# A change to a kernel

A Trainium2 kernel in raw Bass. Each change is traced through the code before it is run; then its result is given, and at the end why.

## The inputs

From the reference program:

~~~python
kernel_name = 'mk_hybrid_d1_jaxref_r4_208a9e'
~~~

The reference program's inputs, by name, type and shape:

~~~text
L0_attn_a_x: float32 [4, 2048, 256]
L0_attn_a_w_qkv: float32 [256, 768]
L0_attn_a_w_proj: float32 [256, 256]
L0_attn_a_b_proj: float32 [256]
L0_attn_b_Wq: float32 [256, 256]
L0_attn_b_Wk: float32 [256, 256]
L0_attn_b_Wv: float32 [256, 256]
L0_attn_b_Wo: float32 [256, 256]
L0_ffn_CB: float32 [256, 256]
L0_ffn_SCB: float32 [256]
L0_ffn_bias: float32 [256]
~~~

## The kernel

This version passes the check below. Parts that the changes do not touch are left out, as marked.

~~~python
from contextlib import ExitStack, contextmanager
import numpy as np
import concourse.bass as bass
from concourse import mybir
F32 = mybir.dt.float32
BF16 = mybir.dt.bfloat16
ALU = mybir.AluOpType
ACT = mybir.ActivationFunctionType
AX = mybir.AxisListType.X
P = 128
B, S, C = 4, 2048, 256
H, D = 16, 16
HG = 4
NG = H // HG
STEPS = B * NG
KC = C // P
QG = 4
GW = S // QG
TG = GW // P
NT = S // P
WIN = 32
WQ = 64
# ... lines 23 to 28 stand in the diff
NEG = -1e30
LOWEST = -3e38
EPS = 1e-5
BUFS = 3
LOOPS = (STEPS - 1) // BUFS
Q_BLOCKS = [(0, 2, 0), (0, 2, 2), (2, 1, 4), (0, 1, 5)]
K_BLOCKS = [(0, 1, 0), (0, 1, 1), (1, 1, 2), (1, 1, 3), (0, 1, 4), (2, 1, 5)]
ROW_LOADS = len(Q_BLOCKS) + len(K_BLOCKS)
# ... lines 37 to 45 stand in the diff
    causal_q[:, GW - P:] = causal_kq.T
    kk = np.arange(P + 2 * WIN)[None, :]
    qq = np.arange(P)[:, None]
    mid = (kk - qq >= 0) & (kk - qq <= 2 * WIN)
    first, last = mid & (kk >= WIN), mid & (kk < P + WIN)
# ... lines 51 to 54 left out
    mid = (k - qq >= 0) & (k - qq <= 2 * WIN)
    first, last = mid & (k >= WIN), mid & (k < P - WIN)
# ... lines 57 to 60 left out
    idx = np.arange(S, dtype=f)
    scale = (f(1.0) / (np.power(f(10000.0), np.arange(0, D, 2, dtype=f) / f(D)) + np.finfo(f).eps)).astype(f)
# ... lines 63 to 69 stand in the diff
    def __init__(self, nc, ctx, first_sem, tag):
        self.nc, self.ctx, self.first_sem, self.tag, self.sems = nc, ctx, first_sem, tag, []
    def sb(self, name, shape, dt=F32):
        return self.ctx.enter_context(self.nc.sbuf_tensor(f"{self.tag}_{name}", shape, dt))
    def ps(self, name, shape):
        return self.ctx.enter_context(self.nc.psum_tensor(f"{self.tag}_{name}", shape, F32))
    def sem(self, name):
        s = self.ctx.enter_context(self.nc.semaphore(f"{self.tag}_{name}", num=self.first_sem + len(self.sems)))
        self.sems.append(s)
        return s
# ... lines 80 to 84 left out
def setup_phase(nc, dram, con, w):
    with ExitStack() as ctx:
# ... lines 87 to 90 left out
        turned = [m.ps(f"turned{k}", [P, 512]) for k in range(KC)]
        with nc.Block() as block:
# ... lines 93 to 112 left out
                dve.tensor_copy(w["ident_b"][:], w["ident"][:]).then_inc(done, 1)
                for k in range(KC):
                    dve.wait_ge(cb_turned, k + 1)
                    dve.tensor_copy(w["ffn"][:, k, :], turned[k][:, 0:C]).then_inc(done, 1)
            @block.tensor
            def _(pe):
                pe.wait_ge(loaded, 16 * 11)
                pe.wait_ge(cb_scaled, KC)
                for k in range(KC):
                    for n in range(KC):
                        last = pe.transpose(turned[k][:, n * P:(n + 1) * P], cb[:, n, k * P:(k + 1) * P], w["ident"][:])
# ... lines 124 to 130 stand in the diff
        X = m.sb("X", [P, NT, C])
        stats = m.sb("stats", [P, TG, 6])
# ... lines 133 to 136 left out
        xn = m.sb("xn", [P, 2, TG, C])
        t_bank = [m.ps(f"t_bank{k}", [P, GW]) for k in range(KC)]
        y_bank = [m.ps(f"y_bank{k}", [P, 2, C]) for k in range(2)]
        x_in = [m.sem(f"x_in{g}") for g in range(QG)]
        x_out = m.sem("x_out")
        consts_in, power_set = m.sem("consts_in"), m.sem("power_set")
        stats_done, mv_done, var_done, rstd_done = (m.sem(n) for n in ("stats_done", "mv_done", "var_done", "rstd_done"))
# ... lines 144 to 166 stand in the diff
                v_pairs = [[(WQ * u, u) for u in (2 * p, 2 * p + 1)] for p in range(NW // 2)]
                ready = lambda g: [p for p in range(NW // 2) if min(QG - 1, (WQ * (2 * p + 1) + P - PAD - 1) // GW) == g]
# ... lines 169 to 190 left out
        def slots():
            for t in range(QG + len(stages) - 1):
                for n in reversed(range(len(stages))):
                    if 0 <= t - n < QG:
# ... lines 195 to 201 stand in the diff
                n += per.get(s, 0)
                if (s, gg) == (stage, g):
                    return n
        def biased_by(stage, g):
# ... lines 206 to 211 stand in the diff
                with nc.Block() as block:
                    yield b, block
                m.barrier_and_clear()
        with batches() as (b, block):
            @block.sync
            def _(sp):
                x_src, x_dst = src(b), dst(b) if dst else None
# ... lines 219 to 226 stand in the diff
                    if stage in ("project", "ffn"):
                        n_y += 2
                    if dst and stage == last_add:
                        sp.wait_ge(y_added, n_y)
# ... lines 231 to 259 stand in the diff
                for stage, g in slots():
                    tiles = range(g * TG, (g + 1) * TG)
# ... lines 262 to 272 left out
                    if stage in norms:
# ... lines 274 to 277 left out
                        if n_norm:
                            dve.wait_ge(rstd_done, n_norm)
                        for i, t in enumerate(tiles):
                            dve.bn_stats(stats[:, i, :], X[:, t, :]).then_inc(stats_done, 1)
                        dve.wait_ge(stats_done, TG * (n_norm + 1))
                        for i in range(TG):
                            dve.bn_aggr(mv[:, i, :], stats[:, i, :]).then_inc(mv_done, 1)
# ... lines 285 to 319 stand in the diff
            def _(pool):
                n_norm = 0
# ... lines 322 to 328 left out
                for stage, g in slots():
                    if stage in norms:
# ... lines 331 to 337 left out
                        if stage == "norm_f":
                            pool.wait_ge(xn_done, TG * n_norm)
                            for t in range(g * TG, (g + 1) * TG):
                                last = pool.tensor_tensor(X[:, t, :], X[:, t, :], w["b_ffn"][:], ALU.add)
                            last.then_inc(biased, 1)
                    if stage == "qkv":
# ... lines 344 to 362 stand in the diff
                            else:
                                out = xT_q[:, k, PAD + g * GW:PAD + (g + 1) * GW]
                            act.activation(out, t_bank[k][:], ACT.Copy).then_inc(turned_out, 1)
                            n_turn += 1
# ... lines 367 to 394 stand in the diff
                            values(p)
            @block.tensor
            def _(pe):
                n_norm = n_turn = n_y = n_qk = n_v = 0
                def rows_product(n, lhs, weights):
                    for i in range(2):
                        for k in range(KC):
                            last = pe.matmul(y_bank[n % 2][:, i, :], lhs(i, k), weights[:, k, :],
                                             start=(k == 0), stop=(k == KC - 1))
# ... lines 404 to 415 stand in the diff
                        for i in range(2):
                            if n_y >= 2:
                                pe.wait_ge(y_added, n_y - 1)
# ... lines 419 to 435 stand in the diff
                            nonlocal n_v
                            if n_v >= 2:
                                pe.wait_ge(v_copied, n_v - 1)
# ... lines 439 to 445 left out
                        for i in range(4):
                            if n_qk >= 2:
                                pe.wait_ge(f_done, n_qk - 1)
                            for k in range(KC):
                                last = pe.matmul(qk_bank[n_qk % 2][:], w[w_qkv][:, k, i * P:(i + 1) * P],
                                                 xT_q[:, k, PAD + g * GW:PAD + (g + 1) * GW],
# ... lines 452 to 458 stand in the diff
def attention_phase(nc, con, w, scr, tag, windows, score_scale):
    KW = P + 2 * WIN
# ... lines 461 to 465 left out
    U = len(units)
    last_unit = {g: max(u for u in range(U) if units[u][0] == g) for g in range(QG)}
# ... lines 468 to 475 left out
    jobs_at = [[i for i in range(len(jobs)) if unit_of[i] == u] for u in range(U)]
    group_jobs = [sum(1 for x in jobs if x[0] <= g) for g in range(QG)]
    max_end = [unit_of[group_jobs[g] - 1] for g in range(QG)]
    with ExitStack() as ctx:
        m = Memory(nc, ctx, w["first_sem"], tag)
        QA = m.sb("QA", [P, BUFS, HG, SP_], BF16)
        KA = m.sb("KA", [P, BUFS, HG, SP_], BF16)
        VT = NW if windows else NT
# ... lines 484 to 497 stand in the diff
            mask_q = m.sb("mask_q", [P, 3, 2 * KW], BF16)
        else:
            mask_f = m.sb("mask_f", [P, P])
            mask_k = m.sb("mask_k", [P, P], BF16)
            mask_q = m.sb("mask_q", [P, GW])
            junk = m.sb("junk", [P, 2, GW], BF16)
        s_bank = m.ps("s_bank", [P, 2, 2, GW])
        m_bank = [m.ps(f"m_bank{i}", [P, GW]) for i in range(2)]
        o_bank = m.ps("o_bank", [P, GW])
        x_bank = m.ps("x_bank", [P, GW])
        setup, set_in = m.sem("setup"), m.sem("set_in")
        qk_in = [m.sem(f"qk_in{k}") for k in range(BUFS)]
        v_in = [m.sem(f"v_in{k}") for k in range(BUFS)]
        low_kept = m.sem("low_kept")
        low_in = [[m.sem(f"low_in{k}{g}") for g in range(QG)] for k in range(BUFS)]
        out_done = [m.sem(f"out_done{i}") for i in range(2)]
        s_done, exp_done, pv_done = m.sem("s_done"), m.sem("exp_done"), m.sem("pv_done")
# ... lines 515 to 521 stand in the diff
                    src = scr["qk"][which].rearrange("o h p d s -> (o h) (p d) s")
                    src = src[bass.ds(step * HG, HG), first * D:(first + n) * D, :]
                    sp.dma_start(dst[row * D:(row + n) * D, buf, :, PAD:PAD + S],
                                 src.rearrange("j r s -> r j s")).then_inc(arrived, 16)
        def load_v(sp, step, buf, arrived):
            src = scr["v"].rearrange("b g p u c -> (b g) p u c")[bass.ds(step, 1)]
            sp.dma_start(V[:, buf].rearrange("p u j c -> p (u j c)"),
                         src.rearrange("o p u c -> (o p) (u c)")).then_inc(arrived, 16)
# ... lines 530 to 554 stand in the diff
                dve.memset(o_bank[:], 0.0).then_inc(setup, 1)
                dve.wait_ge(setup, 4)
            @block.gpsimd
            def _(pool):
                for X in (QA, KA):
                    pool.memset(X[:, :, :, 0:PAD], 0.0).then_inc(low_done, 1)
# ... lines 561 to 565 left out
        def part_of_program(steps, loads, block, exp=True, first_max=0):
            K = len(steps)
# ... lines 568 to 586 left out
            def _(sp):
                n_low = n_out = 0
                for k in range(K):
# ... lines 590 to 595 left out
                    for u in range(U + 2):
                        for g in range(QG):
                            if has_max[k] and max_end[g] + 1 == u:
# ... lines 599 to 603 left out
                                sp.dma_start(QA[ROWS:ROWS + PARTS, max_buf[k], :, PAD + g * GW:PAD + (g + 1) * GW],
                                             kept).then_inc(low_in[k][g], 16)
# ... lines 606 to 616 stand in the diff
                        sp.wait_ge(qk_in[k], 16 * ROW_LOADS)
                        sp.wait_ge(v_in[k], 16)
                    if has_max[k]:
                        for g in range(QG):
# ... lines 621 to 660 stand in the diff
                    buf = exp_buf[k]
                    pe.wait_ge(exp_done, 2 * n_pv + 2)
# ... lines 663 to 679 left out
                def maxima(k, i):
                    nonlocal n_job
                    g, j, t, c, n = jobs[i]
                    buf = max_buf[k]
                    if n_job >= 2:
                        pe.wait_ge(m_free, n_job - 1)
                    bank = m_bank[n_job % 2]
                    q_tile = lambda t: QA[0:ROWS, buf, j, PAD + t * P:PAD + (t + 1) * P]
                    if windows:
                        v = 0 if t == 0 else 2 if t == QT - 2 else 1
                        pe.matmul(bank[:, 0:n], w["ident_b"][:], mask_q[:, v, :], start=True, stop=False)
                        for x in range(2):
                            last = pe.matmul(bank[:, x * KW:(x + 1) * KW], q_tile(t + x),
                                             KA[0:ROWS, buf, j, (t + x) * P:(t + x) * P + KW], start=False, stop=(x == 1))
                    else:
                        last = pe.matmul(bank[:, 0:n], q_tile(t), KA[0:ROWS, buf, j, PAD + c * GW:PAD + c * GW + n],
                                         start=True, stop=True)
                    last.then_inc(m_done, 1)
                    n_job += 1
# ... lines 699 to 724 stand in the diff
                                pe.transpose(x_bank[0:HG * TG, 0:P], top[:, g].rearrange("p j t -> p (j t)"),
                                             w["ident"][:]).then_inc(top_turned, 1)
            @block.scalar
            def _(act):
                n_half = n_pv = 0
                for k in range(K):
                    for u in range(U + 2):
                        if exp and u < U:
                            off = units[u][3]
                            for half in range(2):
# ... lines 735 to 737 left out
                                act.activation(probs[:, n_pv % 2, 2 * half:2 * half + 2, off:GW],
                                               s_bank[:, n_half % 2, :, off:GW], ACT.Exp,
                                               scale=score_scale).then_inc(exp_done, 1)
                                n_half += 1
                            n_pv += 1
                        for g in range(QG):
                            if exp and last_unit[g] + 1 == u:
# ... lines 745 to 752 stand in the diff
                                act.wait_ge(top_turned, n + 1)
                                if n >= 1:
                                    act.wait_ge(split_2, n)
                                act.activation(low[:], x_bank[0:HG * TG, 0:P], ACT.Copy, scale=-1.0).then_inc(low_done, 1)
            @block.vector
            def _(dve):
                n_job = 0
                for k in range(K):
                    for u in range(U + 3):
                        if has_max[k] and u < U:
                            for i in jobs_at[u]:
# ... lines 764 to 778 left out
                                if group_jobs[g] == i + 1:
                                    dve.wait_ge(m_free, n_job)
                                    if k:
                                        dve.wait_ge(top_turned, (k - 1) * QG + g + 1)
                                    dve.tensor_reduce(top[:, g], part[:, :, g * TG:(g + 1) * TG, :], AX,
                                                      ALU.max).then_inc(top_done, 1)
# ... lines 785 to 794 stand in the diff
                    for u in range(U + 2):
                        for g in range(QG):
                            n = k * QG + g
                            if has_max[k] and max_end[g] + 1 == u:
                                half = low_parts[:, n % 2]
                                pool.wait_ge(low_done, n + 1)
                                if n >= 2:
                                    pool.wait_ge(low_kept, 16 * (n - 1))
                                pool.tensor_copy(half[:, 0, :], low[:]).then_inc(split_1, 1)
                                pool.wait_ge(split_1, n + 1)
                                pool.tensor_tensor(rest[:], low[:], half[:, 0, :], ALU.subtract).then_inc(split_2, 1)
                                pool.wait_ge(split_2, n + 1)
                                pool.tensor_copy(half[:, 1, :], rest[:]).then_inc(split_3, 1)
# ... lines 808 to 820 stand in the diff
                for n in range(2):
# ... lines 822 to 839 left out
def program(nc, dram, con, out):
    with ExitStack() as ctx:
        def sb(name, shape, dt=F32):
            return ctx.enter_context(nc.sbuf_tensor(name, shape, dt))
        with nc.semaphore("lowest_free") as lowest:
            first_sem = lowest.num
        w = {"first_sem": first_sem, "qkv_a": sb("qkv_a", [P, KC, 3 * C]), "qkv_b": sb("qkv_b", [P, KC, 3 * C]),
             "proj_a": sb("proj_a", [P, KC, C]), "proj_b": sb("proj_b", [P, KC, C]), "ffn": sb("ffn", [P, KC, C]),
             "b_proj": sb("b_proj", [P, C]), "b_ffn": sb("b_ffn", [P, C]),
             "ident": sb("ident", [P, P]), "ident_b": sb("ident_b", [P, P], BF16)}
        x2 = nc.dram_tensor("x2", (B, S, C), F32, kind="Internal").ap()
        qk = [nc.dram_tensor(n, (B * 2, H // 2, PARTS, D, S), BF16, kind="Internal").ap() for n in ("q_parts", "k_parts")]
# ... lines 852 to 862 stand in the diff
        attention_phase(nc, con, w, {"qk": qk, "v": v_w, "attn": attn, "low": low}, "window", True, D ** -0.5)
# ... lines 864 to 870 left out
def kernel(**inputs):
# ... lines 872 to 876 left out
    arrays, dram, con = {}, {}, {}
    for short, name in _INS.items():
        a = _np.ascontiguousarray(inputs[name])
        arrays[f"in_{short}"] = a
        dram[short] = nc.dram_tensor(f"in_{short}", a.shape, _mybir.dt.from_np(a.dtype), kind="ExternalInput").ap()
    for name, a in constants().items():
        arrays[f"const_{name}"] = a
        con[name] = nc.dram_tensor(f"const_{name}", a.shape, _mybir.dt.from_np(a.dtype), kind="ExternalInput").ap()
# ... lines 885 to 888 left out
~~~

## The check

Each version is built for the chip and then run in the instruction-level simulator with its race detector on. The run must end, and the outputs must be finite and agree with the reference within bounds. A version can fail by a data race, a semaphore race, a deadlock, NaN or inf, wrong values, a read of memory that it has not written, or a refusal by the build. The simulator fills memory that was never written with NaN and refuses most reads of bytes that still belong to an earlier tile.

## Change 1, to the kernel above

~~~diff
--- before.py
+++ after.py
@@ -23,6 +23,7 @@
 NW = S // WQ
 PAD = WIN
 SP_ = S + 2 * PAD
+RING = 4
 PARTS = 3
 ROWS = 6 * D
 VW = D + 1
@@ -37,9 +38,6 @@
 def constants():
     f = np.float32
     ident = np.eye(P, dtype=f)
-    spread = np.zeros((P, P), f)
-    for j in range(HG):
-        spread[32 * j + D, 32 * j:32 * j + 32] = 1.0
     k, q = np.arange(P)[:, None], np.arange(P)[None, :]
     causal_kq = np.where(k > q, NEG, 0.0).astype(f)
     causal_q = np.zeros((P, GW), f)
@@ -63,7 +61,7 @@
     ang = (idx[:, None] * scale[None, :]).astype(f)
     pos = np.stack([np.sin(ang), np.cos(ang)], -1).reshape(S, D).astype(f)
     pos_t = np.ascontiguousarray(np.tile(pos.T, (P // D, 1)))
-    return {"ident": ident, "spread": spread, "causal_kq": causal_kq, "causal_q": causal_q,
+    return {"ident": ident, "causal_kq": causal_kq, "causal_q": causal_q,
             "win_q": np.ascontiguousarray(win_q.reshape(P, -1)), "win_k": np.ascontiguousarray(win_k.reshape(P, -1)),
             "pos_t": pos_t}
 class Memory:
@@ -124,7 +122,7 @@
                     last.then_inc(cb_turned, 1)
         m.barrier_and_clear()
 def token_phase(nc, dram, con, w, scr, tag, src, dst, attn_in, w_proj, b_proj, has_ffn, w_qkv, pos, windows):
-    stages = (["project"] if w_proj is not None else []) + (["norm_f", "ffn"] if has_ffn else []) + (
+    stages = (["turn_a", "project"] if w_proj is not None else []) + (["norm_f", "ffn"] if has_ffn else []) + (
         ["norm_q", "qkv"] if w_qkv is not None else [])
     with ExitStack() as ctx:
         m = Memory(nc, ctx, w["first_sem"], tag)
@@ -144,23 +142,24 @@
         xn_done, turned, turned_out = m.sem("xn_done"), m.sem("turned"), m.sem("turned_out")
         y_done, y_added, biased = m.sem("y_done"), m.sem("y_added"), m.sem("biased")
         if w_proj is not None:
-            at = m.sb("at", [P, KC, S])
+            at = m.sb("at", [P, NT, C])
+            xT_a = m.sb("xT_a", [P, KC, GW])
             at_in = [m.sem(f"at_in{g}") for g in range(QG)]
         if has_ffn:
             xT_f = m.sb("xT_f", [P, KC, GW])
         if w_qkv is not None:
             xT_q = m.sb("xT_q", [P, KC, SP_])
-            F = m.sb("F", [P, 2, GW])
-            R = m.sb("R", [P, 2, GW])
-            parts = m.sb("parts", [P, 2, PARTS, GW], BF16)
-            v_rows = m.sb("v_rows", [P, 2, 2, H, VW])
+            F = m.sb("F", [P, RING, GW])
+            R = m.sb("R", [P, RING, GW])
+            parts = m.sb("parts", [P, RING, PARTS, GW], BF16)
+            v_rows = m.sb("v_rows", [P, RING, 2, H, VW])
             qk_bank = [m.ps(f"qk_bank{k}", [P, GW]) for k in range(2)]
             v_bank = [m.ps(f"v_bank{k}", [P, 2, C]) for k in range(2)]
             qk_done, f_done, hi_done, rest_done, mid_done, low_done = (
                 m.sem(n) for n in ("qk_done", "f_done", "hi_done", "rest_done", "mid_done", "low_done"))
-            parts_out = [m.sem(f"parts_out{i}") for i in range(2)]
+            parts_out = [m.sem(f"parts_out{i}") for i in range(RING)]
             v_done, v_copied = m.sem("v_done"), m.sem("v_copied")
-            v_out = [m.sem(f"v_out{i}") for i in range(2)]
+            v_out = [m.sem(f"v_out{i}") for i in range(RING)]
             if pos:
                 pos_sb = m.sb("pos", [P, S])
             if windows:
@@ -195,7 +194,7 @@
                         yield stages[n], t - n
         norms = [s for s in stages if s.startswith("norm")]
         Y = {"project": 2, "ffn": 2}
-        TURN = {"norm_f": KC, "norm_q": KC}
+        TURN = {"turn_a": KC, "norm_f": KC, "norm_q": KC}
         def upto(per, stage, g):
             n = 0
             for s, gg in slots():
@@ -206,6 +205,7 @@
             if stage == "project":
                 return g + 1
             return (QG if b_proj is not None else 0) + upto({"norm_f": 1}, "norm_f", g)
+        norm_turned = [upto(TURN, stage, g) for stage, g in slots() if stage in norms]
         @contextmanager
         def batches():
             with nc.Fori(0, B) as b:
@@ -219,8 +219,9 @@
                 for g in range(QG):
                     sp.dma_start(X[:, g * TG:(g + 1) * TG, :], x_src[:, g * TG:(g + 1) * TG, :]).then_inc(x_in[g], 16)
                     if w_proj is not None:
-                        sp.dma_start(at[:, :, g * GW:(g + 1) * GW],
-                                     attn_in(b)[:, :, g * GW:(g + 1) * GW]).then_inc(at_in[g], 16)
+                        for h in range(NG):
+                            sp.dma_start(at[:, g * TG:(g + 1) * TG, h * HG * D:(h + 1) * HG * D],
+                                         attn_in(b, h)[:, g * TG:(g + 1) * TG, :]).then_inc(at_in[g], 16)
                 n_qk = n_v = n_y = n_out = 0
                 last_add = "ffn" if has_ffn else "project"
                 for stage, g in slots():
@@ -231,29 +232,34 @@
                         sp.dma_start(x_dst[:, g * TG:(g + 1) * TG, :], X[:, g * TG:(g + 1) * TG, :]).then_inc(x_out, 16)
                         n_out += 1
                     if stage == "qkv":
-                        for which in range(2):
-                            for oc in range(2):
-                                sp.wait_ge(low_done, n_qk + 1)
-                                sp.wait_ge(mid_done, n_qk + 1)
-                                sp.wait_ge(hi_done, n_qk + 1)
-                                for part in range(PARTS):
-                                    sp.dma_start(
-                                        scr["qk"][which][b * 2 + oc, :, part, :, g * GW:(g + 1) * GW],
-                                        parts[:, n_qk % 2, part, :]).then_inc(parts_out[n_qk % 2], 16)
-                                n_qk += 1
-                        for p in ready(g):
+                        todo = list(ready(g))
+                        def store_values(p):
+                            nonlocal n_v
                             sp.wait_ge(v_copied, n_v + 1)
                             for i, (_, u) in enumerate(v_pairs[p]):
                                 sp.dma_start(scr["v"][b, :, :, u, :].rearrange("h p c -> p h c"),
-                                             v_rows[:, n_v % 2, i].rearrange("p (g j) c -> p g (j c)", g=NG)
-                                             ).then_inc(v_out[n_v % 2], 16)
+                                             v_rows[:, n_v % RING, i].rearrange("p (g j) c -> p g (j c)", g=NG)
+                                             ).then_inc(v_out[n_v % RING], 16)
                             n_v += 1
+                        for i in range(4):
+                            if todo:
+                                store_values(todo.pop(0))
+                            sp.wait_ge(low_done, n_qk + 1)
+                            sp.wait_ge(mid_done, n_qk + 1)
+                            sp.wait_ge(hi_done, n_qk + 1)
+                            for part in range(PARTS):
+                                sp.dma_start(
+                                    scr["qk"][i // 2][b * 2 + i % 2, :, part, :, g * GW:(g + 1) * GW],
+                                    parts[:, n_qk % RING, part, :]).then_inc(parts_out[n_qk % RING], 16)
+                            n_qk += 1
+                        for p in todo:
+                            store_values(p)
                 if n_out:
                     sp.wait_ge(x_out, 16 * n_out)
                 if n_qk:
-                    for i in range(2):
-                        sp.wait_ge(parts_out[i], 16 * PARTS * (n_qk // 2))
-                        sp.wait_ge(v_out[i], 32 * (n_v // 2))
+                    for i in range(RING):
+                        sp.wait_ge(parts_out[i], 16 * PARTS * (n_qk // RING))
+                        sp.wait_ge(v_out[i], 32 * (n_v // RING))
             @block.vector
             def _(dve):
                 n_norm = n_y = n_qk = 0
@@ -285,35 +291,36 @@
                         dve.wait_ge(rstd_done, n_norm + 1)
                         dve.wait_ge(mv_done, TG * (n_norm + 1))
                         if n_norm >= 2:
-                            dve.wait_ge(turned, KC * (n_norm - 1))
+                            dve.wait_ge(turned, norm_turned[n_norm - 2])
                         for i, t in enumerate(tiles):
                             dve.tensor_scalar(xn[:, n_norm % 2, i, :], X[:, t, :], mv[:, i, 0:1], rstd[:, i:i + 1],
                                               ALU.subtract, ALU.mult).then_inc(xn_done, 1)
                         n_norm += 1
                         dve.wait_ge(xn_done, TG * n_norm)
                     if stage == "qkv":
-                        def full(n, i):
+                        def full(n):
                             dve.wait_ge(qk_done, n + 1)
-                            if n >= 2:
-                                dve.wait_ge(hi_done, n - 1)
-                                dve.wait_ge(rest_done, n - 1)
+                            if n >= RING:
+                                dve.wait_ge(hi_done, n - RING + 1)
+                                dve.wait_ge(rest_done, n - RING + 1)
                             if pos:
-                                dve.tensor_tensor(F[:, n % 2, :], qk_bank[n % 2][:], pos_sb[:, g * GW:(g + 1) * GW],
+                                dve.tensor_tensor(F[:, n % RING, :], qk_bank[n % 2][:], pos_sb[:, g * GW:(g + 1) * GW],
                                                   ALU.add).then_inc(f_done, 1)
                             else:
-                                dve.tensor_copy(F[:, n % 2, :], qk_bank[n % 2][:]).then_inc(f_done, 1)
+                                dve.tensor_copy(F[:, n % RING, :], qk_bank[n % 2][:]).then_inc(f_done, 1)
                         def rest(n):
                             dve.wait_ge(f_done, n + 1)
                             dve.wait_ge(hi_done, n + 1)
-                            if n >= 2:
-                                dve.wait_ge(mid_done, n - 1)
-                                dve.wait_ge(low_done, n - 1)
-                            dve.tensor_tensor(R[:, n % 2, :], F[:, n % 2, :], parts[:, n % 2, 0, :],
+                            if n >= RING:
+                                dve.wait_ge(mid_done, n - RING + 1)
+                                dve.wait_ge(low_done, n - RING + 1)
+                            dve.tensor_tensor(R[:, n % RING, :], F[:, n % RING, :], parts[:, n % RING, 0, :],
                                               ALU.subtract).then_inc(rest_done, 1)
                         for i in range(4):
-                            full(n_qk + i, i)
-                            if i >= 1:
-                                rest(n_qk + i - 1)
+                            full(n_qk + i)
+                            if i >= 2:
+                                rest(n_qk + i - 2)
+                        rest(n_qk + 2)
                         rest(n_qk + 3)
                         n_qk += 4
             @block.gpsimd
@@ -344,19 +351,23 @@
                         for i in range(4):
                             pool.wait_ge(rest_done, n_qk + 1)
                             pool.wait_ge(mid_done, n_qk + 1)
-                            if n_qk >= 2:
-                                pool.wait_ge(parts_out[n_qk % 2], 16 * PARTS * (n_qk // 2))
-                            pool.tensor_tensor(parts[:, n_qk % 2, 2, :], R[:, n_qk % 2, :], parts[:, n_qk % 2, 1, :],
+                            if n_qk >= RING:
+                                pool.wait_ge(parts_out[n_qk % RING], 16 * PARTS * (n_qk // RING))
+                            pool.tensor_tensor(parts[:, n_qk % RING, 2, :], R[:, n_qk % RING, :], parts[:, n_qk % RING, 1, :],
                                                ALU.subtract).then_inc(low_done, 1)
                             n_qk += 1
             @block.scalar
             def _(act):
                 n_turn = n_qk = n_v = 0
                 for stage, g in slots():
-                    if stage in norms:
+                    if stage in TURN:
                         for k in range(KC):
                             act.wait_ge(turned, n_turn + 1)
-                            if stage == "norm_f":
+                            if stage == "turn_a":
+                                if g >= 1:
+                                    act.wait_ge(y_done, upto(Y, "project", g - 1))
+                                out = xT_a[:, k, :]
+                            elif stage == "norm_f":
                                 if g >= 1:
                                     act.wait_ge(y_done, upto(Y, "ffn", g - 1))
                                 out = xT_f[:, k, :]
@@ -367,28 +378,29 @@
                     if stage == "qkv":
                         def hi(n):
                             act.wait_ge(f_done, n + 1)
-                            if n >= 2:
-                                act.wait_ge(parts_out[n % 2], 16 * PARTS * (n // 2))
-                            act.activation(parts[:, n % 2, 0, :], F[:, n % 2, :], ACT.Copy).then_inc(hi_done, 1)
+                            if n >= RING:
+                                act.wait_ge(parts_out[n % RING], 16 * PARTS * (n // RING))
+                            act.activation(parts[:, n % RING, 0, :], F[:, n % RING, :], ACT.Copy).then_inc(hi_done, 1)
                         def mid(n):
                             act.wait_ge(rest_done, n + 1)
-                            act.activation(parts[:, n % 2, 1, :], R[:, n % 2, :], ACT.Copy).then_inc(mid_done, 1)
+                            act.activation(parts[:, n % RING, 1, :], R[:, n % RING, :], ACT.Copy).then_inc(mid_done, 1)
                         def values(p):
                             nonlocal n_v
                             act.wait_ge(v_done, n_v + 1)
-                            if n_v >= 2:
-                                act.wait_ge(v_out[n_v % 2], 32 * (n_v // 2))
-                            act.activation(v_rows[:, n_v % 2, :, :, 0:D],
+                            if n_v >= RING:
+                                act.wait_ge(v_out[n_v % RING], 32 * (n_v // RING))
+                            act.activation(v_rows[:, n_v % RING, :, :, 0:D],
                                            v_bank[n_v % 2][:].rearrange("p u (h d) -> p u h d", h=H),
                                            ACT.Copy).then_inc(v_copied, 1)
                             n_v += 1
                         todo = list(ready(g))
                         for i in range(4):
                             hi(n_qk + i)
-                            if i >= 1:
-                                mid(n_qk + i - 1)
-                            elif todo:
+                            if i >= 2:
+                                mid(n_qk + i - 2)
+                            if todo:
                                 values(todo.pop(0))
+                        mid(n_qk + 2)
                         mid(n_qk + 3)
                         n_qk += 4
                         for p in todo:
@@ -404,12 +416,12 @@
                     last.then_inc(y_done, 1)
                 for stage, g in slots():
                     if stage == "project":
-                        pe.wait_ge(at_in[g], 16)
+                        pe.wait_ge(turned_out, upto(TURN, "turn_a", g))
                         for i in range(2):
                             if n_y >= 2:
                                 pe.wait_ge(y_added, n_y - 1)
-                            c0 = g * GW + 2 * i * P
-                            rows_product(n_y, lambda t, k: at[:, k, c0 + t * P:c0 + (t + 1) * P], w[w_proj])
+                            c0 = 2 * i * P
+                            rows_product(n_y, lambda t, k: xT_a[:, k, c0 + t * P:c0 + (t + 1) * P], w[w_proj])
                             n_y += 1
                     if stage == "ffn":
                         pe.wait_ge(turned_out, upto(TURN, "norm_f", g))
@@ -419,17 +431,23 @@
                             c0 = 2 * i * P
                             rows_product(n_y, lambda t, k: xT_f[:, k, c0 + t * P:c0 + (t + 1) * P], w["ffn"])
                             n_y += 1
-                    if stage in norms:
-                        pe.wait_ge(xn_done, TG * (n_norm + 1))
+                    if stage in TURN:
+                        if stage == "turn_a":
+                            pe.wait_ge(at_in[g], 16 * NG)
+                        else:
+                            pe.wait_ge(xn_done, TG * (n_norm + 1))
                         for k in range(KC):
-                            if n_norm:
+                            if n_turn >= KC:
                                 pe.wait_ge(turned_out, n_turn - KC + 1)
                             for i in range(TG):
-                                last = pe.transpose(t_bank[k][:, i * P:(i + 1) * P],
-                                                    xn[:, n_norm % 2, i, k * P:(k + 1) * P], w["ident"][:])
+                                if stage == "turn_a":
+                                    rows = at[:, g * TG + i, k * P:(k + 1) * P]
+                                else:
+                                    rows = xn[:, n_norm % 2, i, k * P:(k + 1) * P]
+                                last = pe.transpose(t_bank[k][:, i * P:(i + 1) * P], rows, w["ident"][:])
                             last.then_inc(turned, 1)
                             n_turn += 1
-                        n_norm += 1
+                        n_norm += stage != "turn_a"
                     if stage == "qkv":
                         pe.wait_ge(turned_out, upto(TURN, "norm_q", g))
                         def values(p):
@@ -452,7 +470,7 @@
                                                  start=(k == 0), stop=(k == KC - 1))
                             last.then_inc(qk_done, 1)
                             n_qk += 1
-                            if i == 0 and todo:
+                            if todo:
                                 values(todo.pop(0))
                         for p in todo:
                             values(p)
@@ -484,14 +502,13 @@
         V = m.sb("V", [P, BUFS, VT, HG, VW])
         probs = m.sb("probs", [P, 2, HG, GW])
         o_sb = m.sb("o_sb", [P, 2, GW])
-        inv = m.sb("inv", [P, GW])
-        o_norm = m.sb("o_norm", [P, 2, GW])
+        inv = m.sb("inv", [P, TG, HG])
+        o_norm = m.sb("o_norm", [P, 2, TG, HG, D])
         part = m.sb("part", [P, HG, QT, QG])
         top = m.sb("top", [P, QG, HG, TG])
         low = m.sb("low", [HG * TG, P])
         rest = m.sb("rest", [HG * TG, P])
         low_parts = m.sb("low_parts", [HG * TG, 2, PARTS, P], BF16)
-        spread = m.sb("spread", [P, P])
         if windows:
             mask_f = m.sb("mask_f", [P, 3 * GW])
             mask_k = m.sb("mask_k", [P, 3, GW], BF16)
@@ -515,7 +532,7 @@
         m_done, m_free, part_done, top_done = m.sem("m_done"), m.sem("m_free"), m.sem("part_done"), m.sem("top_done")
         top_turned, low_done, split_1, split_2, split_3, split_4 = (
             m.sem(n) for n in ("top_turned", "low_done", "split_1", "split_2", "split_3", "split_4"))
-        o_copied, sum_spread, inv_done, norm_done = (m.sem(n) for n in ("o_copied", "sum_spread", "inv_done", "norm_done"))
+        o_copied, o_turned, inv_done, norm_done = (m.sem(n) for n in ("o_copied", "o_turned", "inv_done", "norm_done"))
         def load(sp, step, buf, arrived):
             for blocks, dst, which in ((Q_BLOCKS, QA, 0), (K_BLOCKS, KA, 1)):
                 for first, n, row in blocks:
@@ -530,25 +547,24 @@
         with nc.Block() as block:
             @block.sync
             def _(sp):
-                sp.dma_start(spread[:], con["spread"]).then_inc(set_in, 16)
                 if windows:
                     sp.dma_start(mask_f[:, 0:3 * GW], con["win_k"]).then_inc(set_in, 16)
                     sp.wait_ge(setup, 1)
                     sp.dma_start(mask_f[:, 0:6 * KW], con["win_q"]).then_inc(set_in, 16)
-                    sp.wait_ge(set_in, 48)
+                    sp.wait_ge(set_in, 32)
                 else:
                     sp.dma_start(mask_f[:], con["causal_kq"]).then_inc(set_in, 16)
                     sp.dma_start(mask_q[:], con["causal_q"]).then_inc(set_in, 16)
-                    sp.wait_ge(set_in, 48)
+                    sp.wait_ge(set_in, 32)
             @block.vector
             def _(dve):
                 if windows:
+                    dve.wait_ge(set_in, 16)
+                    dve.tensor_copy(mask_k[:].rearrange("p a n -> p (a n)"), mask_f[:]).then_inc(setup, 1)
                     dve.wait_ge(set_in, 32)
-                    dve.tensor_copy(mask_k[:].rearrange("p a n -> p (a n)"), mask_f[:]).then_inc(setup, 1)
-                    dve.wait_ge(set_in, 48)
                     dve.tensor_copy(mask_q[:].rearrange("p a n -> p (a n)"), mask_f[:, 0:6 * KW]).then_inc(setup, 1)
                 else:
-                    dve.wait_ge(set_in, 48)
+                    dve.wait_ge(set_in, 32)
                     dve.tensor_copy(mask_k[:], mask_f[:]).then_inc(setup, 1)
                     dve.memset(junk[:], 0.0).then_inc(setup, 1)
                 dve.memset(part[:], LOWEST).then_inc(setup, 1)
@@ -606,11 +622,10 @@
                                 n_low += 1
                             if exp and last_unit[g] + 2 == u:
                                 sp.wait_ge(norm_done, n_out + 1)
-                                for j in range(HG):
-                                    dst = scr["attn"].rearrange("b (g j d) s -> (b g) j d s", g=NG, j=HG)
-                                    dst = dst[bass.ds(steps[k], 1), j, :, g * GW:(g + 1) * GW]
-                                    sp.dma_start(dst.rearrange("o d s -> (o d) s"),
-                                                 o_norm[32 * j:32 * j + D, n_out % 2, :]).then_inc(out_done[n_out % 2], 16)
+                                dst = scr["attn"][bass.ds(steps[k], 1), :, g * TG:(g + 1) * TG, :]
+                                sp.dma_start(dst.rearrange("o p t c -> (o p) (t c)"),
+                                             o_norm[:, n_out % 2].rearrange("p t j d -> p (t j d)")
+                                             ).then_inc(out_done[n_out % 2], 16)
                                 n_out += 1
                 for k in range(K):
                     if loads[k] is not None:
@@ -621,40 +636,39 @@
                             sp.wait_ge(low_in[k][g], 16)
                 if exp:
                     for i in range(2):
-                        sp.wait_ge(out_done[i], 16 * HG * (n_out // 2))
+                        sp.wait_ge(out_done[i], 16 * (n_out // 2))
             @block.tensor
             def _(pe):
                 n_job = n_half = n_pv = 0
-                def scores(k, u):
+                def scores(k, u, half):
                     nonlocal n_half
                     g, kb, _, off = units[u]
                     buf = exp_buf[k]
-                    if k and u == last_unit.get(g - 1, -1) + 1:
+                    if half == 0 and k and u == last_unit.get(g - 1, -1) + 1:
                         pe.wait_ge(low_in[k - 1][g], 16)
-                    for half in range(2):
-                        if n_half >= 2:
-                            pe.wait_ge(exp_done, n_half - 1)
-                        for i in range(2):
-                            j = 2 * half + i
-                            bank = s_bank[:, n_half % 2, i, :]
-                            if windows:
-                                v = 0 if g == 0 else 2 if g == QG - 1 else 1
-                                pe.matmul(bank, w["ident_b"][:], mask_k[:, v, :], start=True, stop=False)
-                                for n in range(GW // WQ):
-                                    q0 = g * GW + n * WQ
-                                    last = pe.matmul(bank[:, n * WQ:(n + 1) * WQ], KA[0:ROWS + PARTS, buf, j, q0:q0 + P],
-                                                     QA[0:ROWS + PARTS, buf, j, PAD + q0:PAD + q0 + WQ],
-                                                     start=False, stop=(n == GW // WQ - 1))
-                            else:
-                                diag = kb >= TG * g
-                                last = pe.matmul(bank[:, off:GW], KA[0:ROWS + PARTS, buf, j, PAD + kb * P:PAD + (kb + 1) * P],
-                                                 QA[0:ROWS + PARTS, buf, j, PAD + g * GW + off:PAD + (g + 1) * GW],
-                                                 start=True, stop=not diag)
-                                if diag:
-                                    last = pe.matmul(bank[:, off:off + P], w["ident_b"][:], mask_k[:],
-                                                     start=False, stop=True)
-                        last.then_inc(s_done, 1)
-                        n_half += 1
+                    if n_half >= 2:
+                        pe.wait_ge(exp_done, n_half - 1)
+                    for i in range(2):
+                        j = 2 * half + i
+                        bank = s_bank[:, n_half % 2, i, :]
+                        if windows:
+                            v = 0 if g == 0 else 2 if g == QG - 1 else 1
+                            pe.matmul(bank, w["ident_b"][:], mask_k[:, v, :], start=True, stop=False)
+                            for n in range(GW // WQ):
+                                q0 = g * GW + n * WQ
+                                last = pe.matmul(bank[:, n * WQ:(n + 1) * WQ], KA[0:ROWS + PARTS, buf, j, q0:q0 + P],
+                                                 QA[0:ROWS + PARTS, buf, j, PAD + q0:PAD + q0 + WQ],
+                                                 start=False, stop=(n == GW // WQ - 1))
+                        else:
+                            diag = kb >= TG * g
+                            last = pe.matmul(bank[:, off:GW], KA[0:ROWS + PARTS, buf, j, PAD + kb * P:PAD + (kb + 1) * P],
+                                             QA[0:ROWS + PARTS, buf, j, PAD + g * GW + off:PAD + (g + 1) * GW],
+                                             start=True, stop=not diag)
+                            if diag:
+                                last = pe.matmul(bank[:, off:off + P], w["ident_b"][:], mask_k[:],
+                                                 start=False, stop=True)
+                    last.then_inc(s_done, 1)
+                    n_half += 1
                 def values(k, u):
                     nonlocal n_pv
                     g, kb, _, off = units[u]
@@ -699,26 +713,35 @@
                 def take_x_bank(k, u, kind, g):
                     sums, tops, before = uses_before(k, u, kind, g)
                     if before == "sum":
-                        pe.wait_ge(inv_done, sums)
+                        pe.wait_ge(norm_done, sums)
                     if before == "top":
                         pe.wait_ge(low_done, tops)
                 for k in range(K):
                     if has_max[k] and exp and k:
                         pe.wait_ge(qk_in[k - 1], 16 * ROW_LOADS)
                     for u in range(U + 2):
+                        todo = jobs_at[u] if has_max[k] and u < U else []
+                        quarter = len(todo) // 4
                         if exp and u < U:
-                            scores(k, u)
-                        if has_max[k] and u < U:
-                            for i in jobs_at[u]:
-                                maxima(k, i)
+                            scores(k, u, 0)
+                        for i in todo[:quarter]:
+                            maxima(k, i)
+                        if exp and u < U:
+                            scores(k, u, 1)
+                        for i in todo[quarter:2 * quarter]:
+                            maxima(k, i)
                         if exp and 1 <= u <= U:
                             values(k, u - 1)
+                        for i in todo[2 * quarter:]:
+                            maxima(k, i)
                         for g in range(QG):
                             if exp and last_unit[g] + 2 == u:
                                 take_x_bank(k, u, "sum", g)
                                 pe.wait_ge(o_copied, k * QG + g + 1)
-                                pe.matmul(x_bank[:], spread[:], o_sb[:, (k * QG + g) % 2, :], start=True,
-                                          stop=True).then_inc(sum_spread, 1)
+                                for t in range(TG):
+                                    last = pe.transpose(x_bank[:, t * P:(t + 1) * P],
+                                                        o_sb[:, (k * QG + g) % 2, t * P:(t + 1) * P], w["ident"][:])
+                                last.then_inc(o_turned, 1)
                             if has_max[k] and max_end[g] + 1 == u:
                                 take_x_bank(k, u, "top", g)
                                 pe.wait_ge(top_done, k * QG + g + 1)
@@ -745,8 +768,7 @@
                                 n = k * QG + g
                                 act.wait_ge(pv_done, k * U + last_unit[g] + 1)
                                 if n >= 2:
-                                    act.wait_ge(sum_spread, n - 1)
-                                    act.wait_ge(norm_done, n - 1)
+                                    act.wait_ge(o_turned, n - 1)
                                 act.activation(o_sb[:, n % 2, :], o_bank[:], ACT.Copy).then_inc(o_copied, 1)
                             if has_max[k] and max_end[g] + 1 == u:
                                 n = k * QG + g
@@ -785,10 +807,15 @@
                         for g in range(QG):
                             if exp and last_unit[g] + 2 == u:
                                 n = k * QG + g
-                                dve.wait_ge(sum_spread, n + 1)
-                                if n >= 1:
-                                    dve.wait_ge(norm_done, n)
-                                dve.reciprocal(inv[:], x_bank[:]).then_inc(inv_done, 1)
+                                rows = x_bank[:].rearrange("p (t j r) -> p t j r", t=TG, j=HG)
+                                dve.wait_ge(o_turned, n + 1)
+                                dve.reciprocal(inv[:], rows[:, :, :, D]).then_inc(inv_done, 1)
+                                dve.wait_ge(inv_done, n + 1)
+                                if n >= 2:
+                                    dve.wait_ge(out_done[n % 2], 16 * (n // 2))
+                                dve.tensor_tensor(o_norm[:, n % 2], rows[:, :, :, 0:D],
+                                                  inv[:].unsqueeze(3).broadcast_to([P, TG, HG, D]),
+                                                  ALU.mult).then_inc(norm_done, 1)
             @block.gpsimd
             def _(pool):
                 for k in range(K):
@@ -808,13 +835,6 @@
                                 pool.wait_ge(split_3, n + 1)
                                 pool.tensor_tensor(half[:, 2, :], rest[:], half[:, 1, :],
                                                    ALU.subtract).then_inc(split_4, 1)
-                            if exp and last_unit[g] + 2 == u:
-                                pool.wait_ge(inv_done, n + 1)
-                                pool.wait_ge(o_copied, n + 1)
-                                if n >= 2:
-                                    pool.wait_ge(out_done[n % 2], 16 * HG * (n // 2))
-                                pool.tensor_tensor(o_norm[:, n % 2, :], o_sb[:, n % 2, :], inv[:],
-                                                   ALU.mult).then_inc(norm_done, 1)
         with nc.Block() as block:
             @block.sync
             def _(sp):
@@ -852,11 +872,11 @@
         v_w = nc.dram_tensor("v_w", (B, NG, P, NW, HG * VW), F32, kind="Internal").ap()
         v_t = nc.dram_tensor("v_t", (B, NG, P, NT, HG * VW), F32, kind="Internal").ap()
         low = nc.dram_tensor("low_maxima", (BUFS * QG, PARTS, HG, GW), BF16, kind="Internal").ap()
-        attn = nc.dram_tensor("attn", (B, C, S), F32, kind="Internal").ap()
+        attn = nc.dram_tensor("attn", (STEPS, P, NT, HG * D), F32, kind="Internal").ap()
         def rows(x):
             return lambda b: x[bass.ds(b, 1)].rearrange("o (t p) c -> p (o t) c", p=P)
-        def attn_in(b):
-            return attn[bass.ds(b, 1)].rearrange("o (k p) s -> p (o k) s", p=P)
+        def attn_in(b, h):
+            return attn[bass.ds(b * NG + h, 1)].rearrange("h p t c -> (h p) t c")
         setup_phase(nc, dram, con, w)
         token_phase(nc, dram, con, w, {"qk": qk, "v": v_w}, "first", rows(dram["x"]), None, None, None, None, False,
                     "qkv_a", False, True)
~~~

### Trace

1. Hunks in order.
- Constants: `RING = 4` added; `spread` dropped.
- Token phase: new stage `turn_a`, `at` becomes `[P, NT, C]`, new `xT_a`; `F`, `R`, `parts`, `v_rows`, `parts_out`, `v_out` go from 2 to `RING` slots; `TURN` gains `turn_a`; `norm_turned` is new.
- SP: `at` loads become NG DMAs per group; value stores interleave with part stores.
- DVE, Pool, ACT: ring indices, `rest` and `mid` lag by two.
- PE: transposes of `at`, project from `xT_a`, values after every qk product.
- Attention: `spread` gone, `inv`/`o_norm` reshaped, `set_in` counts lowered, one store per group, `scores` split by half, maxima interleaved, four transposes into `x_bank`, DVE does the normalising, Pool's multiply removed.
- Program: `attn` is `(STEPS, P, NT, HG*D)`, and `attn_in(b, h)`.

2. Space. The token phase grows by `xT_a` 4 KiB, `F` 4, `R` 4, `parts` 6, `v_rows` 4.25: about 22 KiB. The visible buffers sum to roughly 109 KiB, plus about 21 KiB of weights, far below the limit. Attention shrinks. PSUM tensors do not change, and only four more semaphores are taken.

3. Layout of the attention output. `o_sb` holds row 32j+d for head j, with the sum at 32j+16. Transposing columns t*128..t*128+127 puts query p of tile t on partition p, at column t*128+32j+r. The view `"p (t j r) -> p t j r"` with t=4, j=4 gives r=32, so `rows[:, :, :, D]` is the sum and `0:D` the values. `o_norm` [P,2,4,4,16] stores 256 elements per partition into `attn[step, p, g*4.., :]`, where `(t c)` is contiguous. On reload, `at[:, tiles, h*64:(h+1)*64]` makes channel 64h+16j+d, the old `(g j d)` order. Transposing `at[:, g*TG+i, k*P:(k+1)*P]` gives channel rows of block k, matching `weights[:, k, :]`. Values agree.

4. Are unwritten rows of `o_bank` carried into the transpose? `dve.memset(o_bank[:], 0.0)` covers them, and the copy to `o_sb` takes all 128 rows. The memset supplies finite data for that copy; padding columns of `x_bank` are never read by DVE.

5. Operands. The multiply reads `rows` from PSUM and `inv` from SBUF. The Trainium skill's PSUM page allows one PSUM tensor input for VectorE, so this is legal; three free dimensions fit. The work could not have stayed on Pool, which cannot touch PSUM.

6. `x_bank` reuse. The last DVE reader is now the multiply, and `take_x_bank` waits `norm_done, sums`. A top after a sum waits that; a sum after a top waits `low_done`. PE never rewrites the bank while DVE or ACT reads it. `uses_before` itself is left out, but its counts keep their meaning, since `norm_done` rises once per sum as `inv_done` did.

7. `inv` lost the wait `norm_done, n`. Can reciprocal n overwrite it while multiply n-1 reads? Reciprocal n waits `o_turned, n + 1`. That transpose follows `take_x_bank`: either it waits norm_done ≥ n itself, or an earlier top on the same PE queue did. So n-1 has completed. `inv` to multiply is covered by `dve.wait_ge(inv_done, n + 1)`.

8. `o_sb` slot n%2: the only reader is now PE, and ACT waits `o_turned, n - 1`, meaning transpose n-2 finished. The removed `norm_done` wait guarded Pool's read, which is gone. `o_norm` n=2 waits out_done[0] ≥ 16, the one store of n=0; the end waits 16*(n_out//2) with n_out = 4K, even.

9. Does DVE waiting on `out_done` close a cycle? SP issues store n-2 at `last_unit[g]+2` of an earlier unit. Before it SP waits on splits that depend on DVE reductions of units already done. No cycle is seen. SP's load waits near the top of each step are left out; nothing printed makes them depend on a later normalisation.

10. PE order in attention. Scores half 0, a quarter of maxima, half 1, a quarter, values, the rest. The slices `[:quarter]`, `[quarter:2*quarter]`, `[2*quarter:]` cover each job once in order, so DVE sees the same sequence. Half h waits exp_done ≥ n_half-1, ACT does halves in order, and `low_in` is waited only for half 0, ahead of both.

11. Setup. Windows: one DMA brings `set_in` to 16, the copy raises `setup` to 1, then the second DMA brings 32. Causal: two DMAs, wait 32. `setup` still reaches 4.

12. `turn_a` in the pipeline. At slot t PE does project(t-1), then turn_a(t). Project waits `turned_out` up to turn_a of that group, issued one slot earlier. ACT overwrites `xT_a` at g≥1 after y_done up to project g-1, which precedes it on PE. `t_bank[k]` waits turned_out ≥ n_turn-KC+1, the copy of its last use. The `at_in` wait of 64 takes all four DMAs, so partial completion cannot satisfy it.

13. `xn` reuse: `turned` now also counts `turn_a`, so KC*(n_norm-1) would be too small. `norm_turned[n_norm - 2]` uses `upto(TURN, ...)`, which counts every turn stage up to that norm in slot order. Correct.

14. Ring. For n=4, full waits hi_done ≥ 1 and rest_done ≥ 1; rest waits mid_done and low_done ≥ 1; hi and Pool wait parts_out[0] ≥ 48. For n=15: 12, and parts_out[3] ≥ 144, stores 3, 7, 11. The last waits are 48*4. Values in windows number 16, each v_out ending at 128; `ready` yields 3, 4, 4, 5 pairs. Value 15 waits v_out[3] ≥ 96, whose third store is value 11, first in SP's group 3 and dependent on v_copied 12 only.

15. Deadlock inside qkv. mid(0) at i=2 needs rest(0), which DVE runs after full(2), which needs product 2. PE reaches product 2 after values of i=1, whose bank waits only on older copies. Product 3 needs full(1). All advance. Across groups, hi(4) needs store 0, which needs only work queued earlier.

16. Value stores now precede the first `low_done` wait. Does anything still order the ones column in `v_rows`? Its writer is left out. `v_copied` reaches back through v_done, `turned_out`, `xn_done` and the rstd chain, but the unseen line cannot be judged; its slot coverage likewise.

17. Weighing: no printed line breaks an order, count or shape. The riskiest access is the multiply reading `x_bank` and `inv`, closed by `pe.wait_ge(norm_done, sums)` with `dve.wait_ge(o_turned, n + 1)`. The forecast is a pass, with the unseen `v_rows` fill as the main residual doubt.

Verdict before the run: it passes the check (chance of passing: 86 in 100).

### Result

The version passed the check.

## Why change 1 passed

A near version deadlocked:

~~~text
DeadlockException: Deadlock detected!
simulate(): machine quiescent with 14 timeline(s) still parked — deadlock:
  Core 0: ACT waits for SP, SP waits for PL, PL waits for ACT.
  The program has branches, so an instruction said to be still to come may never run.
  Core 0: ACT is stuck at I-865 (Activation, kernel.py:388): first_v_out0 (Sem129) is 0 and must be >= 32. SP I-240 (DMACopy, kernel.py:248) would add 16, but comes 16 instructions after I-205, where SP is stuck; 15 more instructions would add to it.
  Core 0
~~~

From that version to this one (the hunks that bear on the fault; one other is left out):

~~~diff
--- before.py
+++ after.py
@@ -153,5 +153,5 @@
             R = m.sb("R", [P, RING, GW])
             parts = m.sb("parts", [P, RING, PARTS, GW], BF16)
-            v_rows = m.sb("v_rows", [P, 2, 2, H, VW])
+            v_rows = m.sb("v_rows", [P, RING, 2, H, VW])
             qk_bank = [m.ps(f"qk_bank{k}", [P, GW]) for k in range(2)]
             v_bank = [m.ps(f"v_bank{k}", [P, 2, C]) for k in range(2)]
@@ -160,5 +160,5 @@
             parts_out = [m.sem(f"parts_out{i}") for i in range(RING)]
             v_done, v_copied = m.sem("v_done"), m.sem("v_copied")
-            v_out = [m.sem(f"v_out{i}") for i in range(2)]
+            v_out = [m.sem(f"v_out{i}") for i in range(RING)]
             if pos:
                 pos_sb = m.sb("pos", [P, S])
@@ -233,21 +233,26 @@
                         n_out += 1
                     if stage == "qkv":
-                        for which in range(2):
-                            for oc in range(2):
-                                sp.wait_ge(low_done, n_qk + 1)
-                                sp.wait_ge(mid_done, n_qk + 1)
-                                sp.wait_ge(hi_done, n_qk + 1)
-                                for part in range(PARTS):
-                                    sp.dma_start(
-                                        scr["qk"][which][b * 2 + oc, :, part, :, g * GW:(g + 1) * GW],
-                                        parts[:, n_qk % RING, part, :]).then_inc(parts_out[n_qk % RING], 16)
-                                n_qk += 1
-                        for p in ready(g):
+                        todo = list(ready(g))
+                        def store_values(p):
+                            nonlocal n_v
                             sp.wait_ge(v_copied, n_v + 1)
                             for i, (_, u) in enumerate(v_pairs[p]):
                                 sp.dma_start(scr["v"][b, :, :, u, :].rearrange("h p c -> p h c"),
-                                             v_rows[:, n_v % 2, i].rearrange("p (g j) c -> p g (j c)", g=NG)
-                                             ).then_inc(v_out[n_v % 2], 16)
+                                             v_rows[:, n_v % RING, i].rearrange("p (g j) c -> p g (j c)", g=NG)
+                                             ).then_inc(v_out[n_v % RING], 16)
                             n_v += 1
+                        for i in range(4):
+                            if todo:
+                                store_values(todo.pop(0))
+                            sp.wait_ge(low_done, n_qk + 1)
+                            sp.wait_ge(mid_done, n_qk + 1)
+                            sp.wait_ge(hi_done, n_qk + 1)
+                            for part in range(PARTS):
+                                sp.dma_start(
+                                    scr["qk"][i // 2][b * 2 + i % 2, :, part, :, g * GW:(g + 1) * GW],
+                                    parts[:, n_qk % RING, part, :]).then_inc(parts_out[n_qk % RING], 16)
+                            n_qk += 1
+                        for p in todo:
+                            store_values(p)
                 if n_out:
                     sp.wait_ge(x_out, 16 * n_out)
@@ -384,7 +388,7 @@
                             nonlocal n_v
                             act.wait_ge(v_done, n_v + 1)
-                            if n_v >= 2:
-                                act.wait_ge(v_out[n_v % 2], 32 * (n_v // 2))
-                            act.activation(v_rows[:, n_v % 2, :, :, 0:D],
+                            if n_v >= RING:
+                                act.wait_ge(v_out[n_v % RING], 32 * (n_v // RING))
+                            act.activation(v_rows[:, n_v % RING, :, :, 0:D],
                                            v_bank[n_v % 2][:].rearrange("p u (h d) -> p u h d", h=H),
                                            ACT.Copy).then_inc(v_copied, 1)
~~~

The riskiest place is the ACT queue, where `values(todo.pop(0))` now sits among `hi` and `mid`. Window group 0 has three pairs, so value 2 is issued at i=2, ahead of mid(1).

In the near version `v_rows` had 2 slots, so value 2 waited `v_out[0]` for 32. SP stored value 0 only after all four rounds of `low_done` waits. ACT had issued only mid(0), so Pool's second low part lacked `mid_done` 2 and SP stood, likely, at `low_done` 2. This is the printed cycle "ACT waits for SP, SP waits for PL, PL waits for ACT", with `first_v_out0` at 0 where 32 was needed.

Here `if n_v >= RING:` leaves values 0 to 3 without a wait. Counts per group are 3, 4, 4, 5; a value issued inside the loop reuses a slot whose store belongs to an earlier group. Value 15 follows `mid(n_qk + 3)`. SP also calls `store_values(todo.pop(0))` before each `low_done` wait while the group still has pairs to store. By hand count either measure alone breaks this cycle (not run).

The deciding rule is from the code and the message: an in-order queue must not wait for a store that stands behind work still to be issued later on that queue.

The trace in hindsight. The forecast was right. Step 14's ring count, with step 15, decided it, but only partly: step 15 follows mid(0) and the products and never places ACT's `values` wait before mid(1), the cycle the near version hit. Step 14 tests value 15, not value 2.

Step 14 is false in "dependent on v_copied 12 only": SP's queue also puts that store behind group 2's waits, up to `low_done` 12. Those need no value of group 3, so its conclusion stands.

Steps 6 and 7 rested on the left-out `uses_before`, step 9 on left-out SP waits, step 16 on the left-out fill of `v_rows`. The pass settles these for the simulator; the chip was not run.

To carry over. When copies that wait for a store are interleaved into an engine's queue, take each copy that reuses a slot and check that the store it waits for, in the storing queue's order, does not stand behind a wait for work the copying engine issues only later.
